# A change to a kernel

A Trainium2 kernel in raw Bass. Each change is traced through the code before it is run; then its result is given, and at the end why.

## The inputs

The reference program's inputs, by name, type and shape:

~~~text
L0_attn_x: float32 [4, 512, 256]
L0_attn_A_log: float32 [256, 16]
L0_attn_D: float32 [256]
L0_attn_x_proj_w: float32 [160, 256]
L0_attn_dt_proj_w: float32 [256, 128]
L0_attn_dt_proj_b: float32 [256]
L0_ffn_gate_w: float32 [256, 8]
L0_ffn_w_gate_up: float32 [8, 256, 1024]
L0_ffn_w_down: float32 [8, 512, 256]
L0_ffn_shared_gate_up: float32 [256, 1024]
L0_ffn_shared_down: float32 [512, 256]
~~~

## The kernel

This version passes the check below. Parts that the changes do not touch are left out, as marked.

~~~python
from contextlib import ExitStack
import concourse.bass as bass
from concourse import mybir
ALU = mybir.AluOpType
ACT = mybir.ActivationFunctionType
F32 = mybir.dt.float32
BF16 = mybir.dt.bfloat16
I32 = mybir.dt.int32
U32 = mybir.dt.uint32
AX = mybir.AxisListType
ds = bass.ds
POOL_OF = 4
P = 128
EPS = 1e-5
class Chain:
    def __init__(self, engine, sem):
        self.engine, self.sem, self.base, self.n = engine, sem, 0, 0
    def link(self, instruction, alone=None):
        self.n += 1
        instruction.then_inc(self.sem, 1)
        self.engine.wait_ge(self.sem, self.base + self.n)
        if alone:
            alone(self.engine)
    def start(self, base):
        self.base, self.n = base, 0
def mamba_moe(nc, x, a_log, d_skip, x_proj_w, dt_w, dt_b, gate_w, w_gu, w_dn, ws_gu, ws_dn, out):
    NB, L, D = x.shape
    N = a_log.shape[1]
    R = dt_w.shape[1]
    E, _, F2 = w_gu.shape
    F = F2 // 2
    H = D // P
    NT = NB * L // P
    TB = L // P
    KF = F // P
    TOP = 2
    PAGES = 4
    BC = 2 * N
    PARTS = 3
    RT = (NT * P * TOP + E * (P - 1)) // P
    RT += RT % 2
    REGION = NT * P + P
    SPARE = RT - NT * TOP
    ROWS = E * REGION + SPARE * P
    W = D + 4
    ID, W1, DW, E0 = D, D + 1, D + 2, D + 3
    assert H == 2 and R == P and L == 512 and F == 512 and E == 8 and N == 16
    slots = nc.dram_tensor("slots_x", (ROWS, W), F32, kind="Internal").ap()
    sums = nc.dram_tensor("sums", (NT * P + P, D), F32, kind="Internal").ap()
# ... lines 50 to 52 left out
    with ExitStack() as ctx:
        def sb(name, shape, dt=F32):
            return ctx.enter_context(nc.sbuf_tensor(name, shape, dt))
        def sem(name):
            return ctx.enter_context(nc.semaphore(name))
# ... lines 58 to 61 left out
        total = both[:].rearrange("p (t d) -> p t d", d=D)
# ... lines 63 to 66 left out
        x1b = vx[:].rearrange("p (j d) -> p j d", j=TB)
        xTb = sb("xTb", [P, TB, H, P])
        sg = sb("sg", [P, F])
# ... lines 70 to 108 left out
        dif = sb("dif", [P, TB])
        edif = sb("edif", [P, TB])
# ... lines 111 to 128 left out
        RING = 4
        ROOM = 2 * H * L * 3 + RING * (H + 1) * L + 2 * H * NB * L
        arena = sb("arena", [P, ROOM])
        at = [0]
        def room(n):
            at[0] += n
            assert at[0] <= ROOM
            return arena[:, at[0] - n:at[0]]
# ... lines 137 to 144 left out
        at[0] = 0
# ... lines 146 to 148 left out
        at[0] = h_at
        xs = room(TB * D).rearrange("p (j d) -> p j d", j=TB)
        drT = room(L)
        at[0] = 0
# ... lines 153 to 161 left out
        bank = [ctx.enter_context(nc.psum_tensor(f"bank{i}", [P, 512], F32)) for i in range(8)]
        psB, psC, psY, psG, psU, psM = bank[0], bank[1:3], bank[3:5], bank[5], bank[6], bank[7]
        psL = psM[:, 0:TB * E]
        psT = [(psG, psU)[j // 2][:, (j % 2) * D:(j % 2 + 1) * D] for j in range(TB)]
        psX = bank[0]
        psO = bank[1]
        psN = bank[2][:, 0:E]
        small_in = sem("small_in")
        x_in = sem("x_in")
        shared_in = sem("shared_in")
# ... lines 172 to 202 left out
        var_ready = sem("var_ready")
        rstd_ready = sem("rstd_ready")
        x1_ready = sem("x1_ready")
        B_kept = sem("B_kept")
        pool_dBu = sem("pool_dBu")
        X_turned = sem("X_turned")
        XT_ready = sem("XT_ready")
        L_made = sem("L_made")
        G_made = sem("G_made")
        U_made = sem("U_made")
        tanh_done = sem("tanh_done")
        silu_done = sem("silu_done")
        hp_ready = sem("hp_ready")
# ... lines 216 to 222 left out
        idx_ready = sem("idx_ready")
# ... lines 224 to 233 left out
        add_done = sem("add_done")
        cum_ready = sem("cum_ready")
        dif_ready = sem("dif_ready")
        edif_ready = sem("edif_ready")
# ... lines 238 to 245 left out
        PAIRS = N // 2
        def alone(engine):
            engine.sem_inc(passed[engine], 1)
        block = ctx.enter_context(nc.Block())
        def gu(e, k, c):
            if isinstance(e, int):
                a = (e * H + k) * F2 + c * F
                return wgu[:, a:a + F]
            return wgu[:, ds(e * (H * F2) + (k * F2 + c * F), F)]
        def channels(b, h):
            return xT[:, ds(b, 1), h, :].rearrange("p o l -> p (o l)")
        def of_batch(buffer, b):
            return buffer[:, ds(b, 1)].rearrange("p o h l -> p (o h) l")
        BY_POOL = [n for n in range(N) if n % POOL_OF != POOL_OF - 1]
        NP, NV = len(BY_POOL), N - len(BY_POOL)
        def dBu_made(engine, b, n):
            before = sum(m in BY_POOL for m in range(n))
            if n in BY_POOL:
                engine.wait_ge(pool_dBu, b * NP + (before + 1))
            else:
                engine.wait_ge(dBu_ready, b * NV + (n - before + 1))
        def dBu_made_before(engine, b, n, back, first):
            if n >= back:
                dBu_made(engine, b, n - back)
            elif not first:
                dBu_made(engine, b - 1, n - back + N)
        def inject(engine, b, g0, n, first):
            engine.wait_ge(B_kept, g0 + (n + 1))
            if not (first and n < RING):
                engine.wait_ge(h_ready, g0 + (n - (RING - 1)))
            if n in BY_POOL:
                alone(engine)
            engine.tensor_tensor(dBu[:, n % RING], du[:, ds(b, 1)].rearrange("p o h l -> p (o h) l"),
                                 Bs[:, n % RING].unsqueeze(1).to_broadcast([P, H, L]),
                                 ALU.mult).then_inc(pool_dBu if n in BY_POOL else dBu_ready, 1)
        @block.sync
        def _(sp):
            def small(dst, src):
                sp.dma_start(dst, src).then_inc(small_in, 16)
# ... lines 285 to 324 left out
            def load(j, s):
                row = sp.value_load(tab_r[0:1, ds(j, 1)], min_val=0, max_val=ROWS - P)
                sp.dma_start(page_in[:, s, :], slots[ds(row, P), :]).then_inc(slot_in[s], 16)
# ... lines 328 to 341 left out
        def _(pool):
# ... lines 343 to 373 left out
            def scan_batch(b, g0, first, last):
                for n in range(N):
                    if n in BY_POOL:
                        inject(pool, b, g0, n, first)
                    if not first and n == 11:
                        scatter(b)
                    if first and n == 10:
                        times_x(NB - 1)
            def scatter(b):
                pool.wait_ge(idx_ready, b)
                alone(pool)
                for j in range(TB):
                    for k in range(TOP):
                        pool.indirect_dma_start(
                            out=slots[:, :],
                            out_offset=bass.IndirectOffsetOnAxis(ap=idx_now[:, j * TOP + k:j * TOP + k + 1], axis=0),
                            in_=x1b[:, j, :], in_offset=None).then_inc(scattered, 16)
            def times_x(b):
                pool.wait_ge(delta_ready, b + 1)
                pool.wait_ge(xT_ready, b + 1)
                alone(pool)
                pool.tensor_tensor(of_batch(du, b), of_batch(delta, b), of_batch(xT, b), ALU.mult).then_inc(du_ready, 1)
            with pool.Fori(0, NB - 1) as b:
                times_x(b)
            pool.wait_ge(du_ready, NB - 1)
            scan_batch(0, 0, True, False)
            pool.wait_ge(du_ready, NB)
            with pool.Fori(1, NB - 1) as b:
                scan_batch(b, b * N, False, False)
            scan_batch(NB - 1, (NB - 1) * N, False, True)
            scatter(NB)
            pool.wait_ge(add_done, NT)
            pool.dma_start(sums_view[:, NT - TB:NT, :], total[:, NT - TB:NT, :]).then_inc(last_begun, 16)
            def add_page(j, s):
                pool.wait_ge(y_read, j + 1)
                if not isinstance(j, int) or j > 0:
                    pool.wait_ge(added, j * 16)
                alone(pool)
                pool.indirect_dma_start(
                    out=sums[:, :], out_offset=bass.IndirectOffsetOnAxis(ap=row_page[:, s:s + 1], axis=0),
                    in_=yo[:, s % 2, :], in_offset=None, compute_op=ALU.add).then_inc(added, 16)
            pool.wait_ge(sums_begun, 16 * NB)
            pool.wait_ge(last_begun, 16)
            for j in range(PAGES):
                add_page(j, j)
# ... lines 419 to 422 left out
        def _(pe):
# ... lines 424 to 432 left out
            def turn(b, first):
                pe.wait_ge(x_in, b * 16 + 16)
                if not first:
                    pe.wait_ge(xT_ready, b)
                for h in range(H):
                    for j in range(TB):
                        last = nc.tensor.transpose(bank[h][:, j * P:(j + 1) * P],
                                                   xs[:, j, h * P:(h + 1) * P], ident[:])
                last.then_inc(x_turned, 1)
            def project(b, first):
                pe.wait_ge(xT_ready, b + 1)
                if not first:
                    pe.wait_ge(dr_kept, b)
                for k in range(H):
                    last = nc.tensor.matmul(bank[2][:], wT[:, k * P:(k + 1) * P], channels(b, k),
                                            start=k == 0, stop=k == H - 1)
                last.then_inc(dr_made, 1)
                if not first:
                    pe.wait_ge(bc_read, b)
                for k in range(H):
                    last = nc.tensor.matmul(bank[3][0:PARTS * BC, :], wbcT[:, k, :], channels(b, k),
                                            start=k == 0, stop=k == H - 1)
                last.then_inc(bc_made, 1)
            def project_delta(b, first):
                pe.wait_ge(dr_kept, b + 1)
                if not first:
                    pe.wait_ge(zb_ready, b)
                for h in range(H):
                    last = nc.tensor.matmul(bank[4 + h][:], wT[:, (2 + h) * P:(3 + h) * P], drT,
                                            start=True, stop=True)
                last.then_inc(z_made, 1)
            turn(0, True)
            project(0, True)
            turn(1, False)
            project_delta(0, True)
            project(1, False)
            with pe.Fori(1, NB - 1) as b:
                turn(b + 1, False)
                project_delta(b, False)
                project(b + 1, False)
            project_delta(NB - 1, False)
            pe.wait_ge(zb_ready, NB)
            pe.wait_ge(bc_read, NB)
            pe.wait_ge(consts, 2)
            def spread_B(b, g, n):
                if not isinstance(g, int) or g > 0:
                    pe.wait_ge(B_kept, g)
                nc.tensor.matmul(psB[:], sel[:, n, :], stack[:, ds(b * L, L)],
                                 start=True, stop=True).then_inc(B_ready, 1)
            def spread_C(b, g, n, first):
                if not (first and n < 2):
                    pe.wait_ge(hC_ready, g - 1)
                nc.tensor.matmul(psC[n % 2][:], sel[:, N + n, :], stack[:, ds(b * L, L)],
                                 start=True, stop=True).then_inc(C_ready, 1)
            def add_y(g, n):
                pe.wait_ge(hC_ready, g + 1)
                for h in range(H):
                    last = nc.tensor.matmul(psY[h][:], ident[:], hC[:, n % 2, h, :], start=n == 0, stop=n == N - 1)
                last.then_inc(y_added, 1)
            def turn_v(b):
                pe.wait_ge(v_ready, b)
                for j in range(TB):
                    for h in range(H):
                        last = nc.tensor.transpose(psT[j][:, h * P:(h + 1) * P], vb[:, h, j * P:(j + 1) * P], ident[:])
                last.then_inc(v_turned, 1)
            def turn_x(b):
                pe.wait_ge(x1_ready, b)
                for j in range(TB):
                    for k in range(H):
                        last = nc.tensor.transpose(psT[j][:, k * P:(k + 1) * P], x1b[:, j, k * P:(k + 1) * P], ident[:])
                last.then_inc(X_turned, 1)
            def logits(b, first):
                pe.wait_ge(XT_ready, b)
                if not first:
                    pe.wait_ge(add_done, b * TB - TB)
                for j in range(TB):
                    for k in range(H):
                        last = nc.tensor.matmul(psL[:, j * E:(j + 1) * E], xTb[:, j, k, :], gw[:, k, :],
                                                start=k == 0, stop=k == H - 1)
                last.then_inc(L_made, 1)
            def ranks(b, first):
                pe.wait_ge(mask_ready, b)
                if not first:
                    pe.wait_ge(cum_ready, b - 1)
                nc.tensor.matmul(psL, tri[:], mask[:].rearrange("p j e -> p (j e)"), start=True, stop=False)
                for j in range(TB):
                    rows = (cum[:] if j == 0 else mask[:, j - 1, :]).unsqueeze(1).to_broadcast([P, TB - j, E])
                    last = nc.tensor.matmul(psL[:, j * E:].rearrange("p (j e) -> p j e", e=E), ones[:], rows,
                                            start=False, stop=j == TB - 1)
                last.then_inc(rank_made, 1)
            def gate_or_up(e, c, x_of, done):
                for k in range(H):
                    last = nc.tensor.matmul((psG, psU)[c][:], x_of(k), gu(e, k, c), start=k == 0, stop=k == H - 1)
                last.then_inc(done, 1)
            def gate(u, e, x_of):
                if not isinstance(u, int) or u > 0:
                    pe.wait_ge(silu_done, u)
                gate_or_up(e, 0, x_of, G_made)
            def up(u, e, x_of):
                if not isinstance(u, int) or u > 0:
                    pe.wait_ge(hp_ready, u)
                gate_or_up(e, 1, x_of, U_made)
            def turn_h(u):
                pe.wait_ge(hp_ready, u + 1)
                for k in range(KF):
                    last = nc.tensor.transpose(psM[:, k * P:(k + 1) * P], hp[:, k * P:(k + 1) * P], ident[:])
                last.then_inc(H_turned, 1)
            def down(u, w, out):
                pe.wait_ge(hT_ready, u + 1)
                for k in range(KF):
                    last = nc.tensor.matmul(out, hT[:, k, :], w(k), start=k == 0, stop=k == KF - 1)
                last.then_inc(O_made, 1)
            def w_shared(k):
                return wds[:, k * D:(k + 1) * D]
            def shared_step(b, m, first):
                if m == 2:
                    turn_v(b)
                if m == 5:
                    turn_x(b)
                if m == 6:
                    logits(b, first)
                if m == 8:
                    ranks(b, first)
                for j in range(TB):
                    u = b * TB + (j - TB)
                    if m == 6 + 2 * j:
                        if j == 0:
                            pe.wait_ge(XT_ready, b)
                        gate(u, E, lambda k: xTb[:, j, k, :])
                    if m == 7 + 2 * j:
                        up(u, E, lambda k: xTb[:, j, k, :])
                    if m == 8 + 2 * j:
                        if j == 0:
                            pe.wait_ge(idx_ready, b)
                        else:
                            pe.wait_ge(add_done, u)
                        turn_h(u)
                    if m == 9 + 2 * j:
                        down(u, w_shared, psM[:, 0:D])
            def scan_batch(b, g0, first, last, second=False):
                if first:
                    spread_B(b, 0, 0)
                    spread_B(b, 1, 1)
                for m in range(N):
                    if m + 2 < N:
                        spread_B(b, g0 + (m + 2), m + 2)
                    elif not last:
                        spread_B(b + 1, g0 + (m + 2), m + 2 - N)
                    spread_C(b, g0 + m, m, first)
                    if m == 2 and not first:
                        pe.wait_ge(v_ready, b)
                    if m >= 2:
                        add_y(g0 + (m - 2), m - 2)
                    if not first:
                        shared_step(b, m, second)
                add_y(g0 + (N - 2), N - 2)
                add_y(g0 + (N - 1), N - 1)
# ... lines 590 to 592 left out
            with pe.Fori(2, NB - 1) as b:
                scan_batch(b, b * N, False, False)
            scan_batch(NB - 1, (NB - 1) * N, False, True)
            x_of_tile = [lambda k, j=j: xTb[:, j, k, :] for j in range(TB)]
            turn_v(NB)
            turn_x(NB)
            logits(NB, False)
            gate(NT - TB, E, x_of_tile[0])
            ranks(NB, False)
# ... lines 602 to 604 left out
            for j in range(TB):
                u = NT - TB + j
                if j == 0:
                    pe.wait_ge(idx_ready, NB)
                if j + 1 < TB:
                    gate(u + 1, E, x_of_tile[j + 1])
                if j > 0:
                    pe.wait_ge(add_done, u)
                turn_h(u)
                if j + 1 < TB:
                    up(u + 1, E, x_of_tile[j + 1])
                down(u, w_shared, psM[:, 0:D])
            def expert_of(j):
                return pe.value_load(tab_e[0:1, ds(j, 1)], min_val=0, max_val=E - 1)
            def w_of(e):
                return lambda k: wdn[:, ds(e * (KF * D) + k * D, D)]
            def turn_page(j, s, fills):
                pe.wait_ge(slot_in[s % PAGES], fills * 16)
                if not isinstance(j, int) or j > 0:
                    pe.wait_ge(page_kept, j)
                for k in range(H):
                    last = nc.tensor.transpose(psX[:, k * P:(k + 1) * P], page_in[:, s % PAGES, k * P:(k + 1) * P],
                                               ident[:])
                last.then_inc(page_turned, 1)
# ... lines 629 to 660 left out
        def _(act):
# ... lines 662 to 664 left out
            def keep_dr(b, first):
                act.wait_ge(dr_made, b + 1)
                if not first:
                    act.wait_ge(z_made, b)
                nc.scalar.activation(drT, bank[2][:], ACT.Copy).then_inc(dr_kept, 1)
            def softplus(b):
                step.start(b * 2)
                act.wait_ge(zb_ready, b + 1)
                alone(act)
                step.link(nc.scalar.activation(of_batch(du, b), of_batch(delta, b), ACT.Abs), alone)
                step.link(nc.scalar.activation(of_batch(du, b), of_batch(du, b), ACT.Exp, scale=-1.0), alone)
                nc.scalar.activation(of_batch(du, b), of_batch(du, b), ACT.Ln, bias=1.0).then_inc(ab_ready, 1)
# ... lines 677 to 682 left out
            def keep_B(b, g, n, first):
                act.wait_ge(B_ready, g + 1)
                dBu_made_before(act, b, n, RING, first)
                nc.scalar.activation(Bs[:, n % RING], psB[:], ACT.Copy).then_inc(B_kept, 1)
            def decays(b, g, n, first):
                if not (first and n < 2):
                    act.wait_ge(h_ready, g - 1)
                    alone(act)
                for h in range(H):
                    last = nc.scalar.activation(dA[:, n % 2, h, :],
                                                delta[:, ds(b, 1), h, :].rearrange("p o l -> p (o l)"), ACT.Exp,
                                                scale=aneg[:, h, n:n + 1])
                last.then_inc(dA_ready, 1)
            def inv_std(count):
                act.wait_ge(var_ready, count)
                step.link(nc.scalar.activation(lnv[:], ve[:], ACT.Ln))
                nc.scalar.activation(r0[:], lnv[:], ACT.Exp, scale=-0.5).then_inc(rstd_ready, 1)
            def keep_hT(u):
                act.wait_ge(H_turned, u + 1)
                if not isinstance(u, int) or u > 0:
                    act.wait_ge(O_made, u)
                nc.scalar.activation(hT[:].rearrange("p k m -> p (k m)"), psM[:], ACT.Copy).then_inc(hT_ready, 1)
            def shared_step(b, m, second):
                if m == 4:
                    inv_std(b)
                if m == 6:
                    act.wait_ge(dif_ready, b)
                    nc.scalar.activation(edif[:], dif[:], ACT.Exp).then_inc(edif_ready, 1)
                if m == 5:
                    act.wait_ge(X_turned, b)
                    if not second:
                        act.wait_ge(U_made, b * TB - TB)
                    for j in range(0, TB, 2):
                        last = nc.scalar.activation(xTb[:, j:j + 2].rearrange("p j k m -> p (j k m)"),
                                                    (psG, psU)[j // 2][:], ACT.Copy)
                    last.then_inc(XT_ready, 1)
                for j in range(TB):
                    u = b * TB + (j - TB)
                    if m == 6 + 2 * j:
                        act.wait_ge(G_made, u + 1)
                        if not isinstance(u, int) or u > 0:
                            act.wait_ge(hp_ready, u)
                        nc.scalar.activation(sg[:], psG[:], ACT.Tanh, scale=0.5).then_inc(tanh_done, 1)
                    if m == 8 + 2 * j:
                        keep_hT(u)
            def scan_batch(b, g0, first, last, second=False):
                step.start(b + (NB * 2 - 1) if not first else NB * 2)
                if first:
                    keep_B(b, 0, 0, True)
                    keep_B(b, 1, 1, True)
                for n in range(N):
                    decays(b, g0 + n, n, first)
                    if n + 2 < N:
                        keep_B(b, g0 + (n + 2), n + 2, first)
                    elif not last:
                        keep_B(b + 1, g0 + (n + 2), n + 2 - N, False)
                    if first and n == 7:
                        softplus(NB - 1)
                    if not first:
                        shared_step(b, n, second)
# ... lines 743 to 746 left out
                scan_batch(b, b * N, False, False)
            scan_batch(NB - 1, (NB - 1) * N, False, True)
            step.start(NB * 3 - 1)
            for m in range(N):
                shared_step(NB, m, False)
            def keep_page(j, s):
                act.wait_ge(page_turned, j + 1)
                if not isinstance(j, int) or j > 1:
                    act.wait_ge(U_made, j + (NT - 1))
                nc.scalar.activation(xTs[:, s % 2].rearrange("p k m -> p (k m)"), psX[:, 0:D],
                                     ACT.Copy).then_inc(page_kept, 1)
            def routed_tile(j, s, first=False, last=False):
                act.wait_ge(G_made, j + (NT + 1))
                act.wait_ge(hp_ready, j + NT)
                nc.scalar.activation(sg[:], psG[:], ACT.Silu).then_inc(silu_done, 1)
                if not first:
                    keep_hT(j + (NT - 1))
                if not last:
                    keep_page(j + 1, s + 1)
# ... lines 766 to 781 left out
        def _(dve):
            step = Chain(dve, v_steps)
            V = nc.vector
# ... lines 785 to 793 left out
            PREP = 4
            def keep_x(b):
                dve.wait_ge(x_turned, b + 1)
                alone(dve)
                for h in range(H):
                    last = V.tensor_copy(channels(b, h), bank[h][:])
                last.then_inc(xT_ready, 1)
            def split(b):
                dve.wait_ge(bc_made, b + 1)
                step.link(V.tensor_copy(stack[:, ds(b * L, L)], bank[3][0:PARTS * BC, :]))
                step.link(V.tensor_tensor(rest, bank[3][0:PARTS * BC, :], stack[:, ds(b * L, L)], ALU.subtract), alone)
                for i in range(1, PARTS):
                    last = V.tensor_copy(stack[i * BC:(i + 1) * BC, ds(b * L, L)], vb[i * BC:(i + 1) * BC, 0, :])
                step.link(last)
                step.link(V.tensor_tensor(vb[2 * BC:3 * BC, 1, :], vb[2 * BC:3 * BC, 0, :],
                                          stack[2 * BC:3 * BC, ds(b * L, L)], ALU.subtract), alone)
                V.tensor_copy(stack[2 * BC:3 * BC, ds(b * L, L)], vb[2 * BC:3 * BC, 1, :]).then_inc(bc_read, 1)
            def add_bias(b):
                dve.wait_ge(z_made, b + 1)
                for h in range(H):
                    last = V.tensor_scalar(delta[:, ds(b, 1), h, :].rearrange("p o l -> p (o l)"), bank[4 + h][:],
                                           dtb[:, h:h + 1], None, ALU.add)
                last.then_inc(zb_ready, 1)
            def finish_delta(b):
                dve.wait_ge(zb_ready, b + 1)
                dve.wait_ge(ab_ready, b + 1)
                alone(dve)
                V.scalar_tensor_tensor(of_batch(delta, b), of_batch(delta, b), 0.0, of_batch(du, b),
                                       ALU.max, ALU.add).then_inc(delta_ready, 1)
            keep_x(0)
            split(0)
            keep_x(1)
            add_bias(0)
            step.start(PREP)
            split(1)
            with dve.Fori(1, NB - 1) as b:
                step.start(b * PREP + PREP)
                keep_x(b + 1)
                add_bias(b)
                finish_delta(b - 1)
                split(b + 1)
            add_bias(NB - 1)
            finish_delta(NB - 2)
            dve.wait_ge(du_ready, NB - 1)
            def scan(b, g, n, first):
                dBu_made(dve, b, n)
                dve.wait_ge(dA_ready, g + 1)
                if not (first and n < 2):
                    dve.wait_ge(hC_ready, g - 1)
                for h in range(H):
                    last = V.tensor_tensor_scan(hs[:, n % 2, h, :], dA[:, n % 2, h, :], dBu[:, n % RING, h, :], 0.0,
                                                ALU.mult, ALU.add)
                last.then_inc(h_ready, 1)
            def project(g, n, first):
                dve.wait_ge(h_ready, g + 1)
                dve.wait_ge(C_ready, g + 1)
                if not (first and n < 2):
                    dve.wait_ge(y_added, g - 1)
                V.tensor_tensor(hC[:, n % 2], hs[:, n % 2], psC[n % 2][:].unsqueeze(1).to_broadcast([P, H, L]),
                                ALU.mult).then_inc(hC_ready, 1)
            def residual(b, second):
                dve.wait_ge(y_added, b * N)
                if not second:
                    dve.wait_ge(scattered, b * (16 * TOP * TB) - 16 * TOP * TB)
                    dve.wait_ge(add_done, b * TB - TB)
                for h in range(H):
                    last = V.scalar_tensor_tensor(vb[:, h, :], xT[:, ds(b - 1, 1), h, :].rearrange("p o l -> p (o l)"),
                                                  dsk1[:, h:h + 1], psY[h][:], ALU.mult, ALU.add)
                last.then_inc(v_ready, 1)
            def inv_std(count):
                dve.wait_ge(rstd_ready, count)
                step.link(V.tensor_tensor(r1[:], r0[:], r0[:], ALU.mult))
                step.link(V.tensor_tensor(r2[:], r1[:], ve[:], ALU.mult))
                step.link(V.tensor_scalar(r3[:], r2[:], -0.5, 1.5, ALU.mult, ALU.add))
                step.link(V.tensor_tensor(rstd[:], r0[:], r3[:], ALU.mult))
            def stats(tiles):
                for j, tile in enumerate(tiles):
                    last = V.bn_stats(st6[:, j, :], tile)
                step.link(last, alone)
                for j in range(TB):
                    last = V.bn_aggr(mv[:, j, :], st6[:, j, :])
                step.link(last)
                V.tensor_scalar(ve[:], mv[:, :, 1], EPS, None, ALU.add).then_inc(var_ready, 1)
            def norm(b):
                inv_std(b)
                for j in range(TB):
                    last = V.tensor_scalar(x1b[:, j, 0:D], psT[j], mv[:, j, 0:1], rstd[:, j:j + 1],
                                           ALU.subtract, ALU.mult)
                last.then_inc(x1_ready, 1)
            def choose(b):
                dve.wait_ge(L_made, b)
                step.link(V.tensor_copy(lg[:].rearrange("p j e -> p (j e)"), psL), alone)
                for j in range(TB):
                    last = V.max(mx8[:, j, :], lg[:, j, :])
                step.link(last, alone)
                for j in range(TB):
                    last = V.max_index(ix8[:, j, :], mx8[:, j, :], lg[:, j, :])
                V.tensor_tensor(dif[:], mx8[:, :, 1], mx8[:, :, 0], ALU.subtract).then_inc(dif_ready, 1)
                step.link(last)
                step.link(V.tensor_copy(ixf[:], ix8[:, :, 0:TOP]))
                picks = ixf[:].rearrange("p j k -> p (j k)")
                step.link(V.tensor_tensor(oh[:], picks.unsqueeze(2).to_broadcast([P, TB * TOP, E]),
                                          iota8[:].unsqueeze(1).to_broadcast([P, TB * TOP, E]), ALU.is_equal))
                both_k = oh[:].rearrange("p (j k) e -> p j k e", k=TOP)
                V.tensor_tensor(mask[:], both_k[:, :, 0, :], both_k[:, :, 1, :], ALU.add).then_inc(mask_ready, 1)
            def weigh(b):
                dve.wait_ge(edif_ready, b)
                V.tensor_scalar(x1b[:, :, ID], ids[:, ds(b * TB - TB, TB)], 0.0, None, ALU.add)
                V.tensor_scalar(x1b[:, :, E0], ixf[:, :, 0], 0.0, None, ALU.add)
                step.link(V.tensor_scalar(eden[:], edif[:], 1.0, None, ALU.add))
                step.link(V.reciprocal(wt0[:], eden[:]))
                step.link(V.tensor_tensor(x1b[:, :, W1], wt0[:], edif[:], ALU.mult))
                step.link(V.tensor_tensor(x1b[:, :, DW], wt0[:], x1b[:, :, W1], ALU.subtract))
            def place(b):
                dve.wait_ge(mask_ready, b)
                step.link(V.tensor_reduce(new8[:], mask[:].rearrange("p j e -> p e j"), AX.X, ALU.add))
                dve.wait_ge(rank_made, b)
                V.tensor_tensor(cum[:], cum[:], new8[:], ALU.add).then_inc(cum_ready, 1)
                step.link(V.tensor_tensor(rank8[:], psL.rearrange("p (j e) -> p j e", e=E),
                                          base8[:].unsqueeze(1).to_broadcast([P, TB, E]), ALU.add))
                both_k = oh[:].rearrange("p (j k) e -> p j k e", k=TOP)
                picks = pick[:].rearrange("p (j k) e -> p j k e", k=TOP)
                for k in range(TOP):
                    last = V.tensor_tensor(picks[:, :, k, :], both_k[:, :, k, :], rank8[:], ALU.mult)
                step.link(last)
                step.link(V.tensor_reduce(slotf[:], pick[:], AX.X, ALU.add))
                V.tensor_copy(idx_now[:], slotf[:]).then_inc(idx_ready, 1)
            def shared_product(u):
                dve.wait_ge(tanh_done, u + 1)
                dve.wait_ge(G_made, u + 1)
                V.scalar_tensor_tensor(sg[:], sg[:], 1.0, psG[:], ALU.add, ALU.mult).then_inc(silu_done, 1)
                dve.wait_ge(silu_done, u + 1)
                dve.wait_ge(U_made, u + 1)
                if not isinstance(u, int) or u > 0:
                    dve.wait_ge(H_turned, u)
                V.scalar_tensor_tensor(hp[:], sg[:], 0.5, psU[:], ALU.mult, ALU.mult).then_inc(hp_ready, 1)
            def add_shared(u, j):
                dve.wait_ge(O_made, u + 1)
                V.tensor_tensor(total[:, ds(u, 1), :].rearrange("p o d -> p (o d)"), x1b[:, j, 0:D], psM[:, 0:D],
                                ALU.add).then_inc(add_done, 1)
            def shared_step(b, m, second):
                if m == 1:
                    residual(b, second)
                if m == 3:
                    dve.wait_ge(v_turned, b)
                    alone(dve)
                    stats(psT)
                if m == 4:
                    norm(b)
                if m == 6:
                    choose(b)
                if m == 7:
                    weigh(b)
                if m == 8:
                    place(b)
                for j in range(TB):
                    u = b * TB + (j - TB)
                    if m == 7 + 2 * j:
                        shared_product(u)
                    if m == 9 + 2 * j:
                        add_shared(u, j)
            SCAN = 19
            def scan_batch(b, g0, first, last, second=False):
                for n in range(N):
                    if n not in BY_POOL:
                        inject(dve, b, g0, n, first)
                    if n >= 1:
                        project(g0 + (n - 1), n - 1, first)
                    elif not first:
                        project(g0 - 1, N - 1, False)
                    scan(b, g0 + n, n, first)
                    if first and n == 9:
                        finish_delta(NB - 1)
                    if not first:
                        shared_step(b, n, second)
                if last:
                    project(g0 + (N - 1), N - 1, False)
# ... lines 971 to 976 left out
                scan_batch(b, b * N, False, False)
            step.start((NB - 2) * SCAN + NB * PREP)
            scan_batch(NB - 1, (NB - 1) * N, False, True)
            residual(NB, False)
            dve.wait_ge(v_turned, NB)
            alone(dve)
            stats(psT)
            norm(NB)
            choose(NB)
            weigh(NB)
            place(NB)
# ... lines 988 to 1003 left out
            V.tensor_scalar(tab_e[:], esum[0:1, :], float(E - 1), None, ALU.min).then_inc(table_ready, 1)
            for j in range(1, TB):
                shared_product(NT - TB + j)
                add_shared(NT - TB + j - 1, j - 1)
            add_shared(NT - 1, TB - 1)
            def read_meta(j, s, fills):
                dve.wait_ge(slot_in[s], fills * 16)
                if not isinstance(j, int) or j >= PAGES:
                    dve.wait_ge(added, (j - (PAGES - 1)) * 16)
                alone(dve)
                here = page_in[:, s, :]
                V.tensor_copy(row_page[:, s:s + 1], here[:, ID:ID + 1])
                step.link(V.tensor_scalar(w_match[:, s:s + 1], here[:, E0:E0 + 1], esum[:, ds(j, 1)],
                                          here[:, DW:DW + 1], ALU.is_equal, ALU.mult))
                V.tensor_tensor(w_page[:, s:s + 1], w_match[:, s:s + 1], here[:, W1:W1 + 1],
                                ALU.add).then_inc(meta_read, 1)
            def keep_y(j, s):
                dve.wait_ge(O_made, j + (NT + 1))
                dve.wait_ge(meta_read, j + 1)
                if not isinstance(j, int) or j > 1:
                    dve.wait_ge(added, (j - 1) * 16)
                V.tensor_scalar(yo[:, s % 2, :], psO[:, 0:D], w_page[:, s % PAGES:s % PAGES + 1], None,
                                ALU.mult).then_inc(y_read, 1)
            def routed_tile(j, s, fills):
                read_meta(j, s, fills)
                dve.wait_ge(silu_done, j + (NT + 1))
                dve.wait_ge(U_made, j + (NT + 1))
                dve.wait_ge(H_turned, j + NT)
                V.tensor_tensor(hp[:], sg[:], psU[:], ALU.mult).then_inc(hp_ready, 1)
                if not isinstance(j, int) or j > 0:
                    keep_y(j - 1, s - 1)
# ... lines 1035 to 1043 left out
            FIN = 6
            def finish(b, s, fills):
                step.start(b * FIN + head)
                dve.wait_ge(final_in[s], fills * 16)
                alone(dve)
                rows = [vfin[:, ds(b * TB + j, 1), :].rearrange("p o d -> p (o d)") for j in range(TB)]
                stats(rows)
                inv_std(b + (NB + 1))
                for j in range(TB):
                    last = V.tensor_scalar(rows[j], rows[j], mv[:, j, 0:1], rstd[:, j:j + 1],
                                           ALU.subtract, ALU.mult)
                last.then_inc(out_ready, 1)
# ... lines 1056 to 1058 left out
_INS = ["L0_attn_x", "L0_attn_A_log", "L0_attn_D", "L0_attn_x_proj_w", "L0_attn_dt_proj_w", "L0_attn_dt_proj_b",
        "L0_ffn_gate_w", "L0_ffn_w_gate_up", "L0_ffn_w_down", "L0_ffn_shared_gate_up", "L0_ffn_shared_down"]
def kernel(**inputs):
# ... lines 1062 to 1067 left out
    for name in _INS:
        a = _np.ascontiguousarray(inputs[name])
        arrays[f"in_{name}"] = a
        args.append(nc.dram_tensor(f"in_{name}", a.shape, _mybir.dt.from_np(a.dtype), kind="ExternalInput").ap())
    out = nc.dram_tensor("out_0", inputs["L0_attn_x"].shape, _mybir.dt.float32, kind="ExternalOutput").ap()
# ... lines 1073 to 1076 left out
~~~

## The check

Each version is built for the chip and then run in the instruction-level simulator with its race detector on. The run must end, and the outputs must be finite and agree with the reference within bounds. A version can fail by a data race, a semaphore race, a deadlock, NaN or inf, wrong values, a read of memory that it has not written, or a refusal by the build. The simulator fills memory that was never written with NaN and refuses most reads of bytes that still belong to an earlier tile.

## Change 1, to the kernel above

~~~diff
--- before.py
+++ after.py
@@ -165,6 +165,7 @@
         psT = [(psG, psU)[j // 2][:, (j % 2) * D:(j % 2 + 1) * D] for j in range(TB)]
         psX = bank[0]
         psO = bank[1]
+        psT_last = [bank[j // 2][:, (j % 2) * D:(j % 2 + 1) * D] for j in range(TB)]
         psN = bank[2][:, 0:E]
         small_in = sem("small_in")
         x_in = sem("x_in")
@@ -203,6 +204,7 @@
         var_ready = sem("var_ready")
         rstd_ready = sem("rstd_ready")
         x1_ready = sem("x1_ready")
+        x1_kept = sem("x1_kept")
         B_kept = sem("B_kept")
         pool_dBu = sem("pool_dBu")
         X_turned = sem("X_turned")
@@ -256,6 +258,15 @@
             return xT[:, ds(b, 1), h, :].rearrange("p o l -> p (o l)")
         def of_batch(buffer, b):
             return buffer[:, ds(b, 1)].rearrange("p o h l -> p (o h) l")
+        def tiles_at(b, m, part, second):
+            found = []
+            for j in range(TB):
+                at = 8 + 3 * j + part
+                if at == m:
+                    found.append((b * TB + (j - TB), j))
+                elif at == m + N and not second:
+                    found.append((b * TB + (j - 2 * TB), j))
+            return found
         BY_POOL = [n for n in range(N) if n % POOL_OF != POOL_OF - 1]
         NP, NV = len(BY_POOL), N - len(BY_POOL)
         def dBu_made(engine, b, n):
@@ -375,10 +386,16 @@
                 for n in range(N):
                     if n in BY_POOL:
                         inject(pool, b, g0, n, first)
-                    if not first and n == 11:
+                    if not first and n == 6:
+                        keep_x1(b)
+                    if not first and n == 12:
                         scatter(b)
                     if first and n == 10:
                         times_x(NB - 1)
+            def keep_x1(b):
+                pool.wait_ge(x1_ready, b)
+                alone(pool)
+                nc.gpsimd.tensor_copy(total[:, ds(b * TB - TB, TB), :], x1b[:, :, 0:D]).then_inc(x1_kept, 1)
             def scatter(b):
                 pool.wait_ge(idx_ready, b)
                 alone(pool)
@@ -401,6 +418,7 @@
             with pool.Fori(1, NB - 1) as b:
                 scan_batch(b, b * N, False, False)
             scan_batch(NB - 1, (NB - 1) * N, False, True)
+            keep_x1(NB)
             scatter(NB)
             pool.wait_ge(add_done, NT)
             pool.dma_start(sums_view[:, NT - TB:NT, :], total[:, NT - TB:NT, :]).then_inc(last_begun, 16)
@@ -465,11 +483,14 @@
             project(0, True)
             turn(1, False)
             project_delta(0, True)
+            turn(2, False)
             project(1, False)
-            with pe.Fori(1, NB - 1) as b:
-                turn(b + 1, False)
+            with pe.Fori(1, NB - 2) as b:
                 project_delta(b, False)
+                turn(b + 2, False)
                 project(b + 1, False)
+            project_delta(NB - 2, False)
+            project(NB - 1, False)
             project_delta(NB - 1, False)
             pe.wait_ge(zb_ready, NB)
             pe.wait_ge(bc_read, NB)
@@ -489,13 +510,13 @@
                 for h in range(H):
                     last = nc.tensor.matmul(psY[h][:], ident[:], hC[:, n % 2, h, :], start=n == 0, stop=n == N - 1)
                 last.then_inc(y_added, 1)
-            def turn_v(b):
+            def turn_v(b, psT):
                 pe.wait_ge(v_ready, b)
                 for j in range(TB):
                     for h in range(H):
                         last = nc.tensor.transpose(psT[j][:, h * P:(h + 1) * P], vb[:, h, j * P:(j + 1) * P], ident[:])
                 last.then_inc(v_turned, 1)
-            def turn_x(b):
+            def turn_x(b, psT):
                 pe.wait_ge(x1_ready, b)
                 for j in range(TB):
                     for k in range(H):
@@ -544,31 +565,32 @@
                 last.then_inc(O_made, 1)
             def w_shared(k):
                 return wds[:, k * D:(k + 1) * D]
-            def shared_step(b, m, first):
-                if m == 2:
-                    turn_v(b)
-                if m == 5:
-                    turn_x(b)
+            x_of_tile = [lambda k, j=j: xTb[:, j, k, :] for j in range(TB)]
+            def shared_step(b, m, second):
+                if m == 3:
+                    if not second:
+                        pe.wait_ge(hp_ready, b * TB - TB)
+                    turn_v(b, psT)
                 if m == 6:
-                    logits(b, first)
-                if m == 8:
-                    ranks(b, first)
-                for j in range(TB):
-                    u = b * TB + (j - TB)
-                    if m == 6 + 2 * j:
-                        if j == 0:
-                            pe.wait_ge(XT_ready, b)
-                        gate(u, E, lambda k: xTb[:, j, k, :])
-                    if m == 7 + 2 * j:
-                        up(u, E, lambda k: xTb[:, j, k, :])
-                    if m == 8 + 2 * j:
-                        if j == 0:
-                            pe.wait_ge(idx_ready, b)
-                        else:
-                            pe.wait_ge(add_done, u)
-                        turn_h(u)
-                    if m == 9 + 2 * j:
-                        down(u, w_shared, psM[:, 0:D])
+                    turn_x(b, psT)
+                if m == 7:
+                    logits(b, second)
+                if m == 9:
+                    ranks(b, second)
+                for u, j in tiles_at(b, m, 0, second):
+                    if j == 0:
+                        pe.wait_ge(XT_ready, b)
+                    gate(u, E, x_of_tile[j])
+                for u, j in tiles_at(b, m, 1, second):
+                    up(u, E, x_of_tile[j])
+                for u, j in tiles_at(b, m, 2, second):
+                    if j == 0:
+                        pe.wait_ge(idx_ready, b)
+                    else:
+                        pe.wait_ge(add_done, u)
+                    turn_h(u)
+                for u, j in tiles_at(b, m, 3, second):
+                    down(u, w_shared, psM[:, 0:D])
             def scan_batch(b, g0, first, last, second=False):
                 if first:
                     spread_B(b, 0, 0)
@@ -593,9 +615,17 @@
             with pe.Fori(2, NB - 1) as b:
                 scan_batch(b, b * N, False, False)
             scan_batch(NB - 1, (NB - 1) * N, False, True)
-            x_of_tile = [lambda k, j=j: xTb[:, j, k, :] for j in range(TB)]
-            turn_v(NB)
-            turn_x(NB)
+            left = NT - TB - 2
+            pe.wait_ge(add_done, left)
+            turn_h(left)
+            gate(left + 1, E, x_of_tile[TB - 1])
+            turn_v(NB, psT_last)
+            down(left, w_shared, psM[:, 0:D])
+            up(left + 1, E, x_of_tile[TB - 1])
+            pe.wait_ge(add_done, left + 1)
+            turn_h(left + 1)
+            down(left + 1, w_shared, psM[:, 0:D])
+            turn_x(NB, psT_last)
             logits(NB, False)
             gate(NT - TB, E, x_of_tile[0])
             ranks(NB, False)
@@ -702,29 +732,33 @@
                 if not isinstance(u, int) or u > 0:
                     act.wait_ge(O_made, u)
                 nc.scalar.activation(hT[:].rearrange("p k m -> p (k m)"), psM[:], ACT.Copy).then_inc(hT_ready, 1)
+            def keep_xTb(b, banks, second):
+                act.wait_ge(X_turned, b)
+                if not second:
+                    act.wait_ge(U_made, b * TB - TB)
+                for j in range(0, TB, 2):
+                    last = nc.scalar.activation(xTb[:, j:j + 2].rearrange("p j k m -> p (j k m)"),
+                                                banks[j // 2][:], ACT.Copy)
+                last.then_inc(XT_ready, 1)
+            def exp_dif(b):
+                act.wait_ge(dif_ready, b)
+                nc.scalar.activation(edif[:], dif[:], ACT.Exp).then_inc(edif_ready, 1)
+            def tanh_gate(u):
+                act.wait_ge(G_made, u + 1)
+                if not isinstance(u, int) or u > 0:
+                    act.wait_ge(hp_ready, u)
+                nc.scalar.activation(sg[:], psG[:], ACT.Tanh, scale=0.5).then_inc(tanh_done, 1)
             def shared_step(b, m, second):
-                if m == 4:
+                if m == 5:
                     inv_std(b)
                 if m == 6:
-                    act.wait_ge(dif_ready, b)
-                    nc.scalar.activation(edif[:], dif[:], ACT.Exp).then_inc(edif_ready, 1)
-                if m == 5:
-                    act.wait_ge(X_turned, b)
-                    if not second:
-                        act.wait_ge(U_made, b * TB - TB)
-                    for j in range(0, TB, 2):
-                        last = nc.scalar.activation(xTb[:, j:j + 2].rearrange("p j k m -> p (j k m)"),
-                                                    (psG, psU)[j // 2][:], ACT.Copy)
-                    last.then_inc(XT_ready, 1)
-                for j in range(TB):
-                    u = b * TB + (j - TB)
-                    if m == 6 + 2 * j:
-                        act.wait_ge(G_made, u + 1)
-                        if not isinstance(u, int) or u > 0:
-                            act.wait_ge(hp_ready, u)
-                        nc.scalar.activation(sg[:], psG[:], ACT.Tanh, scale=0.5).then_inc(tanh_done, 1)
-                    if m == 8 + 2 * j:
-                        keep_hT(u)
+                    keep_xTb(b, (psG, psU), second)
+                if m == 8:
+                    exp_dif(b)
+                for u, j in tiles_at(b, m, 0, second):
+                    tanh_gate(u)
+                for u, j in tiles_at(b, m, 2, second):
+                    keep_hT(u)
             def scan_batch(b, g0, first, last, second=False):
                 step.start(b + (NB * 2 - 1) if not first else NB * 2)
                 if first:
@@ -747,8 +781,16 @@
                 scan_batch(b, b * N, False, False)
             scan_batch(NB - 1, (NB - 1) * N, False, True)
             step.start(NB * 3 - 1)
-            for m in range(N):
-                shared_step(NB, m, False)
+            left = NT - TB - 2
+            keep_hT(left)
+            tanh_gate(left + 1)
+            inv_std(NB)
+            keep_hT(left + 1)
+            keep_xTb(NB, bank[0:2], False)
+            exp_dif(NB)
+            for j in range(TB):
+                tanh_gate(NT - TB + j)
+                keep_hT(NT - TB + j)
             def keep_page(j, s):
                 act.wait_ge(page_turned, j + 1)
                 if not isinstance(j, int) or j > 1:
@@ -824,14 +866,19 @@
             split(0)
             keep_x(1)
             add_bias(0)
+            keep_x(2)
             step.start(PREP)
             split(1)
-            with dve.Fori(1, NB - 1) as b:
+            with dve.Fori(1, NB - 2) as b:
                 step.start(b * PREP + PREP)
-                keep_x(b + 1)
                 add_bias(b)
                 finish_delta(b - 1)
+                keep_x(b + 2)
                 split(b + 1)
+            step.start(NB * PREP - PREP)
+            add_bias(NB - 2)
+            finish_delta(NB - 3)
+            split(NB - 1)
             add_bias(NB - 1)
             finish_delta(NB - 2)
             dve.wait_ge(du_ready, NB - 1)
@@ -855,7 +902,7 @@
                 dve.wait_ge(y_added, b * N)
                 if not second:
                     dve.wait_ge(scattered, b * (16 * TOP * TB) - 16 * TOP * TB)
-                    dve.wait_ge(add_done, b * TB - TB)
+                    dve.wait_ge(x1_kept, b - 1)
                 for h in range(H):
                     last = V.scalar_tensor_tensor(vb[:, h, :], xT[:, ds(b - 1, 1), h, :].rearrange("p o l -> p (o l)"),
                                                   dsk1[:, h:h + 1], psY[h][:], ALU.mult, ALU.add)
@@ -874,7 +921,7 @@
                     last = V.bn_aggr(mv[:, j, :], st6[:, j, :])
                 step.link(last)
                 V.tensor_scalar(ve[:], mv[:, :, 1], EPS, None, ALU.add).then_inc(var_ready, 1)
-            def norm(b):
+            def norm(b, psT):
                 inv_std(b)
                 for j in range(TB):
                     last = V.tensor_scalar(x1b[:, j, 0:D], psT[j], mv[:, j, 0:1], rstd[:, j:j + 1],
@@ -927,31 +974,30 @@
                 if not isinstance(u, int) or u > 0:
                     dve.wait_ge(H_turned, u)
                 V.scalar_tensor_tensor(hp[:], sg[:], 0.5, psU[:], ALU.mult, ALU.mult).then_inc(hp_ready, 1)
-            def add_shared(u, j):
+            def add_shared(u, b):
                 dve.wait_ge(O_made, u + 1)
-                V.tensor_tensor(total[:, ds(u, 1), :].rearrange("p o d -> p (o d)"), x1b[:, j, 0:D], psM[:, 0:D],
-                                ALU.add).then_inc(add_done, 1)
+                dve.wait_ge(x1_kept, b)
+                row = total[:, ds(u, 1), :].rearrange("p o d -> p (o d)")
+                V.tensor_tensor(row, row, psM[:, 0:D], ALU.add).then_inc(add_done, 1)
             def shared_step(b, m, second):
                 if m == 1:
                     residual(b, second)
-                if m == 3:
+                if m == 4:
                     dve.wait_ge(v_turned, b)
                     alone(dve)
                     stats(psT)
-                if m == 4:
-                    norm(b)
-                if m == 6:
+                if m == 5:
+                    norm(b, psT)
+                if m == 7:
                     choose(b)
-                if m == 7:
+                if m == 8:
                     weigh(b)
-                if m == 8:
+                if m == 9:
                     place(b)
-                for j in range(TB):
-                    u = b * TB + (j - TB)
-                    if m == 7 + 2 * j:
-                        shared_product(u)
-                    if m == 9 + 2 * j:
-                        add_shared(u, j)
+                for u, j in tiles_at(b, m, 1, second):
+                    shared_product(u)
+                for u, j in tiles_at(b, m, 3, second):
+                    add_shared(u, b)
             SCAN = 19
             def scan_batch(b, g0, first, last, second=False):
                 for n in range(N):
@@ -977,11 +1023,15 @@
                 scan_batch(b, b * N, False, False)
             step.start((NB - 2) * SCAN + NB * PREP)
             scan_batch(NB - 1, (NB - 1) * N, False, True)
+            left = NT - TB - 2
             residual(NB, False)
             dve.wait_ge(v_turned, NB)
             alone(dve)
-            stats(psT)
-            norm(NB)
+            stats(psT_last)
+            add_shared(left, NB - 1)
+            shared_product(left + 1)
+            norm(NB, psT_last)
+            add_shared(left + 1, NB - 1)
             choose(NB)
             weigh(NB)
             place(NB)
@@ -1004,8 +1054,8 @@
             V.tensor_scalar(tab_e[:], esum[0:1, :], float(E - 1), None, ALU.min).then_inc(table_ready, 1)
             for j in range(1, TB):
                 shared_product(NT - TB + j)
-                add_shared(NT - TB + j - 1, j - 1)
-            add_shared(NT - 1, TB - 1)
+                add_shared(NT - TB + j - 1, NB)
+            add_shared(NT - 1, NB)
             def read_meta(j, s, fills):
                 dve.wait_ge(slot_in[s], fills * 16)
                 if not isinstance(j, int) or j >= PAGES:
~~~

### Trace

1. Inventory, in diff order.
- `psT_last`: a new view of banks 0 and 1.
- `x1_kept`: a new semaphore.
- `tiles_at`: a new schedule of tiles over steps 8 + 3j + part, wrapping into the next batch.
- Pool: `keep_x1` at n == 6 copies `x1b[:, :, 0:D]` into `total`; the scatter moves from n == 11 to n == 12; a tail call `keep_x1(NB)` is added.
- PE preparation: `turn` runs two batches ahead.
- PE: `turn_v` and `turn_x` take the banks as an argument; `shared_step` is restaged over psG, psU and psM; the tail finishes two left-over tiles.
- ACT: the helpers `keep_xTb`, `exp_dif` and `tanh_gate` are added, restaged, with a new tail.
- DVE preparation: `keep_x` runs two ahead, and one trip is peeled.
- DVE: `residual` waits on `x1_kept` instead of `add_done`; `norm` takes the banks; `add_shared(u, b)` adds in place in `total` and waits on `x1_kept`; the steps are restaged and the tail changed.
Parts of `kernel`, the ACT preparation loop, and the calls just before the `Fori(2, NB - 1)` loops are left out.

2. Schedule arithmetic. TB = 4 and N = 16. Part 0 falls at 8, 11, 14, 17; part 1 at 9, 12, 15, 18; part 2 at 10, 13, 16, 19; part 3 at 11, 14, 17, 20. Values of 16 and above wrap. For batch argument b, the wrapped work is `turn_h` of j=2 at m=0; `gate` of j=3 and `down` of j=2 at m=1; `up` of j=3 at m=2; `turn_h` of j=3 at m=3; `down` of j=3 at m=4. The index `b * TB + (j - 2 * TB)` gives u = 2 and 3 at b = 2, so no tile is skipped or repeated.

3. Preparation. Can `turn(2)` overwrite banks 0 and 1 before they are read? It waits `xT_ready` at 2, which `keep_x(1)` raises. On DVE the order is `keep_x(1)`, `add_bias(0)`, `keep_x(2)`, `split(1)`. `keep_x(2)` needs `x_turned` 3, and PE reaches `turn(2)` after `project_delta(0)`, which needs only `dr_kept` 1. In loop trip b=1, `turn(3)` waits `xT_ready` 3, already due from `keep_x(2)`; `project(2)` waits `bc_read` 2 from `split(1)`. The last trip, b=NB-3, turns NB-1. Each split makes four links, and the peeled base NB*4 - 4 equals (NB-2)*4 + 4. No cycle or gap appears in the printed part.

4. Is the new Pool copy legal, and does it read written bytes? Source and destination are SBUF, so the Trainium skill's ban on GpSimd access to PSUM is not touched. `norm(b)` writes `x1b[:, j, 0:D]` and increments `x1_ready`; `keep_x1(b)` has `pool.wait_ge(x1_ready, b)`. `weigh` writes only columns D and above, disjoint from the copy. The destination rows (b-1)*4 to (b-1)*4+3 could share bytes with `xT` of batch b-1 through `both`, whose declaration is left out. Even then, the printed `residual(b)` read precedes `norm(b)` through `v_ready`, `v_turned` and the statistics chain, so the copy comes later.

5. Batch 1, with `second` true, by the numbers. DVE runs `residual(1, True)` at m=1, stats at 4, norm at 5, choose at 7, weigh at 8, place at 9. Pool copies at n=6 and raises `x1_kept` to 1. PE runs `turn_v` at 3, `turn_x` at 6, logits at 7, ranks at 9. `ranks` waits `mask_ready` 1, made by choose at step 7; place waits `rank_made` 1. Tile u=0 is gated at 8, upped at 9, turned at 10 after `idx_ready` 1, and sent down at 11. `add_shared(0, 1)` at m=11 needs `O_made` 1 and `x1_kept` 1, both obtainable. Tile u=1 goes down at 14 and needs the same `x1_kept` value. Nothing in these steps stops batch 1.

6. PSUM across the wrap. Does `turn_v` at m=3 overwrite psG or psU while tile j=3 of the previous batch still needs them? PE first waits `hp_ready` at `b * TB - TB`; at b=2 that is 4, raised by the product of u=3, which is the last reader of psU and follows the psG read. `logits(2)` at m=7 waits `add_done` 4, the last psM read of the previous batch. `keep_xTb` waits `U_made` 4 before it overwrites `xTb`. The bank guards are in place.

7. Batch 2, m=0. PE `turn_h(2)` waits `hp_ready` 3, made in batch 1 at m=15, and `add_done` 2, made at m=14. ACT `keep_hT(2)` waits `H_turned` 3. All are obtainable. The last `add_y` of batch 1 needs the DVE projection at n=0 of batch 2, and DVE can issue it because PE spread the final C at batch 1 m=15.

8. Batch 2, m=1, DVE. `residual(2, False)` waits `y_added` 32, `scattered` 2*128 - 128 = 128, and `x1_kept` 1. Pool provides the second by its eight scatters of 16 and the third by `keep_x1(1)`. Next, `tiles_at(2, 1, 3, False)` gives at = 8 + 6 + 3 = 17 = 1 + 16, hence (u=2, j=2), and the call is `add_shared(u, b)`, that is `add_shared(2, 2)`. Its waits are `O_made` 3 and `dve.wait_ge(x1_kept, b)`, so `x1_kept` 2. Tile 2 belongs to the data of `keep_x1(1)`, which gave only 1. Who gives the second increment?

9. The only increment of `x1_kept` is in `keep_x1`. `keep_x1(2)` is issued by Pool in batch 2 at n=6, after `pool.wait_ge(x1_ready, b)` with b=2. `x1_ready` is raised only by `norm`, once per call: `norm(1)` gives 1 and `norm(2)` gives 2. `norm(2)` stands at `if m == 5` on the same DVE stream, behind the wait at m=1. DVE at m=1 therefore waits on Pool, and Pool waits on an instruction later in DVE's own stream. No other engine raises either semaphore. Pool also stalls earlier in any case, since `inject` needs later `h_ready` values from DVE.

10. Can the argument differ in some trip? The Python number m is unrolled inside each batch, and b is the batch number in the `Fori(2, NB - 1)` body and in the final call `scan_batch(NB - 1, ...)`. Both have `second` false, so the wrapped call always asks for b while only b - 1 can be counted. The same demand returns at m=4 for u=3. The tail uses `add_shared(left, NB - 1)` and so asks for the right count, but execution does not get there. A timing change cannot help, since the cycle is in program order.

11. Remaining places. `psT_last` lies in banks 0 and 1; `turn_v(NB, psT_last)` follows `v_ready` NB, whose `residual(NB)` waits `y_added` NB*16, so the last C projections out of bank 1 are complete and bank 0's last B was kept. The tail order on DVE, `stats(psT_last)`, `add_shared(left, NB - 1)`, `shared_product(left + 1)`, matches PE's `turn_v`, `down(left)`, `up(left + 1)`. No fault earlier than batch 2 comes out of these lines.

12. Weighing. The printed lines show no race or refusal met before the second routed batch. The wait in `add_shared(2, 2)` cannot be met on any schedule: DVE needs `x1_kept` 2, Pool needs `x1_ready` 2, and DVE makes that only four steps later. The forecast is a hang in batch 2 at m=1.

Verdict before the run: it deadlocks (chance of passing: 3 in 100).

### Result

The version deadlocked.

~~~text
DeadlockException: Deadlock detected!
simulate(): machine quiescent with 16 timeline(s) still parked — deadlock:
  Core 0: PE waits for DVE, DVE waits for PL, PL waits for ACT, ACT waits for PE.
  The program has branches, so an instruction said to be still to come may never run.
  Core 0: PE is stuck at I-1309 (Matmult, kernel.py:506): hC_ready (Sem130) is 33 and must be >= 34. DVE I-4198 (TensorTensor, kernel.py:899) adds 1 on each pass of its loop, and DVE is stuck in that loop at I-4220; 32 more instructions would add to it.
  Core 0: DVE is stuck at I-4220 (TensorTensor, kernel.py:981): x1_kept (Sem137) is 1 and must be >= 2. PL I-611 (TensorCopy, kernel.py:398) adds 1 on each pass of its loop, and PL is stuck in that loop at I-607; 2 more instructions would add to it.
  Core 0: PL is stuck at I-607 (EventSemaphore, just before kernel.py:289): B_kept (Sem138) is 38 and must be >= 39. ACT I-3178 (Activation, kernel.py:716) adds 1 on each pass of its loop, and ACT is stuck in that loop at I-3207; 29 more instructions would add to it.
  Core 0: ACT is stuck at I-3207 (EventSemaphore, just before kernel.py:734): H_turned (Sem148) is 3 and must be >= 4. PE I-1282 (Matmult, kerne
~~~

## Trying a fix

Step 9 of the trace found the DVE wait of this cycle. The message's DVE wait, `x1_kept` 1 against 2, is `add_shared(2, 2)`; PL, parked at `B_kept` 38 against 39, has yet to reach `keep_x1(2)`. Wrapped tiles, at m=1 and m=4, must ask for b - 1; the tail's counts are right.

~~~diff
--- before.py
+++ after.py
@@ -998,5 +998,5 @@
                     shared_product(u)
                 for u, j in tiles_at(b, m, 3, second):
-                    add_shared(u, b)
+                    add_shared(u, b if m == 11 + 3 * j else b - 1)
             SCAN = 19
             def scan_batch(b, g0, first, last, second=False):
~~~

Direct tiles at m=11 and m=14 still wait for b; wrapped ones at m=1 and m=4 wait for b - 1, which covers the rows that they read. The next `x1_kept` increment follows `norm(b)` at m=5, so it comes after both waits. No count or space changes. Steps 2 to 5 and the tail order recount without a second cycle; the left-out transfers of `total` remain the main risk. Chance of passing: 88 in 100.

The patched version passed the check.

The run confirms that the demand for the count of b at m=1 and m=4 was the fault, and that no second deadlock or race lay behind it in the simulator; the patched version was not run on a chip. The patch cures the fault. It gives up no wrapped tile, no overlap and no part of the change. The tail calls already name the right batch, so no other printed place needs mending. The transfers of `total` other than Pool's last one stand in left-out lines, so the printed code cannot settle the forecast's worry about them; the pass settles it for the simulator only.

## Why change 1 failed

The deciding rule comes from the code: a tile's wait must ask for no count whose increment depends on a later instruction of the waiting engine. `tiles_at` carries late tiles into the next batch's steps, but the call passed the current b. Before the change no tile crossed over: the last `add_shared` stood at m = 15 of its own batch and waited only for `O_made`.

A chip would hang too (not run): the wait cannot be met in program order, and the Trainium skill's page on debugging hangs lists unsatisfiable semaphore waits as a cause.

The trace in hindsight. Steps 8 and 9 decided it, and they hold: the wait for the second `x1_kept` stands ahead of the `norm(2)` that it depends on. Step 9 explains Pool's earlier stall by `h_ready`; `inject` at n = 6 does need 35 with 34 made, but the printed stop is the wait before it, on `B_kept`. The printed cycle therefore closes through ACT and PE: ACT waits for the `turn_h` of u = 3, and PE stands before it at m = 3, waiting for `hC_ready` 34 from DVE. The shorter cycle of step 9, through `x1_ready`, lies behind that one, and both need the same DVE wait. The patched version keeps the two-ahead preparation, the `psT_last` tail and the Pool copy, which settles the doubts of steps 3, 4, 6 and 11 for the simulator only. Step 4 rested on the left-out declaration of `both`, and steps 5 and 10 partly on left-out calls and loop headers for `second` and b.

To carry over. When a software-pipelining change carries a batch's last tiles into the next batch's steps, check that every batch-numbered wait on those tiles covers what the owner's batch needs, and that the awaited increment does not depend on a later instruction of the waiting engine. The owner's number is the usual choice; a higher one is safe only where its increment can still arrive.
